# A change to a kernel

A Trainium2 kernel in raw Bass. Each change is traced through the code before it is run; then its result is given, and at the end why.

## The inputs

The reference program's inputs, by name, type and shape:

~~~text
L0_attn_x: float32 [16, 512, 128]
L0_attn_ln1_g: float32 [128]
L0_attn_ln1_b: float32 [128]
L0_attn_WQ: float32 [128, 128]
L0_attn_bQ: float32 [128]
L0_attn_WK: float32 [128, 128]
L0_attn_bK: float32 [128]
L0_attn_WV: float32 [128, 128]
L0_attn_bV: float32 [128]
L0_attn_WO: float32 [128, 128]
L0_attn_bO: float32 [128]
L0_attn_Wg: float32 [128, 128]
L0_attn_bg: float32 [128]
L0_attn_A: float32 [64]
L0_attn_Bw: float32 [128, 64]
L0_attn_Cw: float32 [64, 128]
L0_attn_ln2_g: float32 [128]
L0_attn_ln2_b: float32 [128]
L0_attn_W1: float32 [128, 512]
L0_attn_b1: float32 [512]
L0_attn_W2: float32 [512, 128]
L0_attn_b2: float32 [128]
L0_ffn_norm_weight: float32 [128]
L0_ffn_gate_weight: bfloat16 [8, 128]
L0_ffn_gate_bias: bfloat16 [8]
L0_ffn_mlp1_weight: bfloat16 [8, 256, 128]
L0_ffn_mlp1_bias: bfloat16 [8, 256]
L0_ffn_mlp2_weight: bfloat16 [8, 128, 128]
L0_ffn_mlp2_bias: bfloat16 [8, 128]
~~~

## The kernel

This version passes the check below. Parts that the changes do not touch are left out, as marked.

~~~python
from contextlib import ExitStack
import numpy as np
import concourse.bass as bass
from concourse import mybir
ALU = mybir.AluOpType
ACT = mybir.ActivationFunctionType
AX = mybir.AxisListType
F32 = mybir.dt.float32
BF16 = mybir.dt.bfloat16
B, T, D = 16, 512, 128
P = 128
NT = T // P
H, DH = 16, 8
NPAIR = H // 2
HG = 4
NG = H // HG
NCH = NG * NT
N = 64
DFF = 512
NJ = DFF // P
E, I = 8, 128
VW = 32
NPART = 3
QK = 6 * DH
ROWS = QK + NPART
EPS = 1e-5
LIMIT, ALPHA = 7.0, 1.702
G_LIMIT = float(LIMIT / (1.0 + np.exp(-ALPHA * LIMIT)))
SCALE = float(1.0 / np.sqrt(np.float32(DH)))
NEG = -1e30
TIE = -1e-37
CONSTS = 4
class Signal:
    def __init__(self, sem, per):
        self.sem, self.per = sem, per
def build(nc, a, out):
    with ExitStack() as ctx:
        def sb(name, shape, dt=F32):
            return ctx.enter_context(nc.sbuf_tensor(name, shape, dt))
        def signal(name, per):
            return Signal(ctx.enter_context(nc.semaphore(name)), per)
        ps = ctx.enter_context(nc.psum_tensor("ps", [P, 8, 512], F32))
        def bank(k):
            return ps[:, k, :]
        def bank_t(k):
            return ps[:, k, :].rearrange("p (t d) -> p t d", t=NT)
        def bank_bf(k, part=0):
            return ps[:, k, :].bitcast(BF16)[:, T * part:T * (part + 1)]
        ident = sb("ident", [P, P])
        identb = sb("identb", [P, P], BF16)
        mask = sb("mask", [P, 2, 2 * P], BF16)
        sel = sb("sel", [P, E, P], BF16)
        tie = sb("tie", [P, E, E])
        half = sb("half", [P, NT])
        wq, wk, wv, wo, wg = (sb(n, [P, P]) for n in ("wq", "wk", "wv", "wo", "wg"))
        bw = sb("bw", [P, P])
        cw = sb("cw", [P, P])
        ncw = sb("ncw", [P, P])
        w1 = sb("w1", [P, DFF])
        w2 = sb("w2", [P, NJ, P])
        cols = {n: sb(n, [P, 1]) for n in ("ln1_g", "ln1_b", "bQ", "bK", "ln2_g", "ln2_b")}
        b1c = sb("b1c", [P, NJ])
        acol = sb("acol", [P, 1])
        rows = {n: sb("row_" + n, [P, P]) for n in ("bV", "bg", "b2", "nw")}
        gbias_b = sb("gbias_b", [P, E], BF16)
        gbias = sb("gbias", [P, E])
        gw = sb("gw", [P, E], BF16)
        m1 = sb("m1", [P, E, 2, P], BF16)
        m2 = sb("m2", [P, E, P])
        mb_b = sb("mb_b", [P, E, 2], BF16)
        mbias = sb("mbias", [P, E, 2])
        b2st = sb("b2st", [P, P], BF16)
        xl = sb("xl", [P, 2, NT, D])
        stats = sb("stats", [P, NT, 6])
        mv = sb("mv", [P, NT, 2])
        r1, r1t, vv, vvt, r2, r2t, sq, sqm, rs = (
            sb(n, [P, NT]) for n in ("r1", "r1t", "vv", "vvt", "r2", "r2t", "sq", "sqm", "rs"))
        xn = sb("xn", [P, 2, NT, D])
# ... lines 79 to 89 left out
        qz = [sb(f"qz{i}", [P, NPAIR, T], BF16) for i in range(2)]
        kd = [sb(f"kd{i}", [P, NPAIR, T], BF16) for i in range(2)]
# ... lines 92 to 99 left out
        NPT = 4
# ... lines 101 to 148 left out
        masks_set = signal("masks_set", 1)
# ... lines 150 to 167 left out
        r2_step = signal("r2_step", 4)
# ... lines 169 to 189 left out
        s_ps = signal("s_ps", 2 * NCH)
# ... lines 191 to 242 left out
        spare = {}
        def apart(eng, b):
            if not isinstance(b, int):
                eng.sem_inc(spare[eng], 1)
        def set_spare(eng, name):
            spare[eng] = ctx.enter_context(nc.semaphore(name))
        def done(signal, batch, count=None):
            value = batch * signal.per + (signal.per if count is None else count)
            if isinstance(value, int) and value <= 0:
                return blank_set.sem, 1
            return signal.sem, value
        x_d = a["x"].rearrange("b (t p) d -> b p t d", p=P)
        o_d = out.rearrange("b (t p) d -> b p t d", p=P)
        def row_of(v):
            return v.rearrange("(o d) -> o d", o=1).broadcast_to([P, v.shape[0]])
        def col_of(v, n=1):
            return v.rearrange("(j p) -> p j", j=n)
        WEIGHTS = [
            (wq[:], a["WQ"]), (wk[:], a["WK"]), (bw[:, 0:N], a["Bw"]), (wv[:], a["WV"]), (wg[:], a["Wg"]),
            *((cols[n][:], col_of(a[n])) for n in ("ln1_g", "ln1_b", "bQ", "bK")), (acol[0:N, :], col_of(a["A"])),
            (rows["bV"][:], row_of(a["bV"])), (rows["bg"][:], row_of(a["bg"])), (rows["nw"][:], row_of(a["norm_weight"])),
        ]
        LATER_WEIGHTS = [
            (gw[:], a["gate_weight"].rearrange("e h -> h e")), (gbias_b[:], row_of(a["gate_bias"])),
            (mb_b[:], a["mlp1_bias"].rearrange("e (i s) -> i e s", s=2)), (cw[0:N, :], a["Cw"]), (wo[:], a["WO"]),
            (ncw[N:N + 1, :], a["bO"].rearrange("(o d) -> o d", o=1)),
            *((b2st[E * c:E * (c + 1), :], a["mlp2_bias"]) for c in range(NPART)),
            (w1[:], a["W1"]), (w2[:], a["W2"].rearrange("(j p) d -> p j d", j=NJ)),
            *((cols[n][:], col_of(a[n])) for n in ("ln2_g", "ln2_b")),
            (b1c[:], col_of(a["b1"], NJ)), (rows["b2"][:], row_of(a["b2"])),
        ]
        EXPERTS = [
            (m1raw[:], a["mlp1_weight"].rearrange("e (i s) h -> i e s h", s=2)),
            (m2raw[:], a["mlp2_weight"].rearrange("e h i -> h e i")),
        ]
        BLANKS = [
            (half[:], -0.5), (ident[:], 0.0), (identb[:], 0.0), (bw[:, N:], 0.0), (cw[N:, :], 0.0), (ncw[:], 0.0), (b2st[:], 0.0),
            (mask[:], 0.0), (tie[:], 0.0), (sel[:], 0.0),
        ]
        two_ones = float(np.array([0x3F803F80], np.uint32).view(np.float32)[0])
        LATER_BLANKS = [
            (kd[0][:].rearrange("p n t -> p (n t)").bitcast(F32), two_ones), (cp[:], 0.0), (st[:], 0.0),
        ]
        ONES = [(st[N:N + 1], 1.0), *((va[:, i, :, :, DH:DH + 1], 1.0) for i in range(2))]
        ALL_BLANKS = len(BLANKS) + len(LATER_BLANKS)
        N_MASKS = 3 + NPART
        qk_d = nc.dram_tensor("qk_parts", (2, P, 6, T), BF16, kind="Internal").ap()
        nm_d = nc.dram_tensor("minus_maxima", (NPART * H, T), BF16, kind="Internal").ap()
        def at(tensor, b):
            return tensor[b] if isinstance(b, int) else tensor[bass.ds(b, 1)].rearrange("o p t d -> (o p) t d")
        block = ctx.enter_context(nc.Block())
        def schedule(eng, body):
            for b in range(-2, 2):
                body(b, b % 2)
            with eng.Fori(1, B // 2 - 1) as pair:
                body(2 * pair, 0)
                body(2 * pair + 1, 1)
            for b in range(B - 2, B + 1):
                body(b, b % 2)
        def has(b):
            return not isinstance(b, int) or 0 <= b < B
        def all_set(eng):
            for s, n in ((blank_set, ALL_BLANKS + len(ONES)), (va_set, 1), (ident_set, 2), (weights_in, 16 * len(WEIGHTS)),
                         (later_weights_in, 16 * len(LATER_WEIGHTS)), (consts, CONSTS)):
                eng.wait_ge(s.sem, n)
        def start(b, which):
            return isinstance(b, int) and b == which
        @block.sync
        def _(sp):
            sp.dma_start(xl[:, 0], at(x_d, 0)).then_inc(x_in.sem, 16)
            for dst, src in WEIGHTS:
                sp.dma_start(dst, src).then_inc(weights_in.sem, 16)
            sp.wait_ge(*done(stats_ok, 0))
            sp.dma_start(xl[:, 1], at(x_d, 1)).then_inc(x_in.sem, 16)
            sp.wait_ge(blank_set.sem, len(BLANKS))
            for dst, src in LATER_WEIGHTS:
                sp.dma_start(dst, src, allow_slow_non_contiguous=True).then_inc(later_weights_in.sem, 16)
            def body(b, q):
                if has(b) and has(b + 2):
                    sp.wait_ge(*done(xn_ok, b))
                    sp.dma_start(xl[:, q], at(x_d, b + 2)).then_inc(x_in.sem, 16)
                if has(b - 1):
                    sp.wait_ge(*done(ob_ok, b - 1))
                    sp.dma_start(at(o_d, b - 1), ob[:]).then_inc(out_st.sem, 16)
                if has(b):
                    sp.dma_start(xr[:], at(x_d, b)).then_inc(xr_in.sem, 16)
                if start(b, -2):
                    all_set(sp)
                if has(b + 2):
                    sp.wait_ge(*done(stacks_in, b + 1))
                    for n, parts in enumerate((qp, kp)):
                        sp.wait_ge(*done(qklo_ok, b + 2, n + 1))
                        for first, count in ((0, 3), (3, 2), (5, 1)):
                            src = parts[:, 0:count] if n else \
                                parts[:, 3 - count:4 - count].to_broadcast([P, count, T])
                            sp.dma_start(qk_d[n, :, first:first + count], src).then_inc(qk_out.sem, 16)
                    if start(b, -1):
                        sp.wait_ge(stacks_set.sem, 1)
                    sp.wait_ge(*done(sT_ps, b))
                    sp.wait_ge(*done(qk_out, b + 2))
                    for par in range(2):
                        first = 64 * par
                        for n, dst in enumerate((qz[q][first:first + QK], kd[q][first:first + QK])):
                            src = qk_d[n].rearrange("(p two d) c t -> two (d c) p t", two=2, d=DH)[par]
                            sp.dma_start(dst, src).then_inc(stacks_in.sem, 16)
                if has(b + 1):
                    sp.wait_ge(*done(nmT_ok, b + 1))
                    sp.wait_ge(*done(shift_in, b))
                    sp.dma_start(nm_d, nmT[:]).then_inc(nm_out.sem, 16)
                    sp.wait_ge(*done(nm_out, b + 1))
                    for par in range(2):
                        sp.dma_start(qz[1 - q][64 * par + QK:64 * par + ROWS],
                                     nm_d.rearrange("(r p two) t -> two r p t", r=NPART, two=2)[par]).then_inc(shift_in.sem, 16)
                    sp.wait_ge(*done(xn_ok, b + 1))
                    sp.wait_ge(*done(x1_ok, b))
                    sp.dma_start(xnr[:], xn[:, 1 - q]).then_inc(xn_copied.sem, 16)
                    sp.wait_ge(*done(xc_ok, b + 1))
                    sp.wait_ge(*done(z_ok, b))
                    sp.dma_start(xcr[:], xc[:, 1 - q]).then_inc(xc_copied.sem, 16)
            schedule(sp, body)
            sp.wait_ge(*done(out_st, B - 1))
        @block.tensor
        def _(pe):
            pe.wait_ge(ident_set.sem, 2)
            pe.wait_ge(experts_in.sem, 16 * len(EXPERTS))
            for k in range(6):
                for c in range(4):
                    if k < 4:
                        src = m1raw[:, 2 * k + c // 2, c % 2, :]
                    else:
                        src = m2raw[:, 4 * (k - 4) + c, :]
                    mm = nc.tensor.transpose(bank_bf(k)[:, P * c:P * (c + 1)], src, identb[:])
                mm.then_inc(expert_ps.sem, 1)
            pe.wait_ge(weights_in.sem, 16 * len(WEIGHTS))
            def score_t(b, q, n, par, pr):
                g, j = n // NT, n % NT
                w_q = 2 * P if j < NT - 1 else P
                rows = slice(64 * par, 64 * par + ROWS)
                return nc.tensor.matmul(bank(2 * (n % 2) + par)[:, 2 * P * pr:2 * P * pr + w_q],
                                        kd[q][rows, 2 * g + pr, P * j:P * (j + 1)],
                                        qz[q][rows, 2 * g + pr, P * j:P * j + w_q], start=True, stop=True)
            def score(b, q, n, par, pr):
                g, i = n // NT, n % NT
                lo = 0 if i else P
                rows = slice(64 * par, 64 * par + QK)
                nc.tensor.matmul(bank(4 + par)[:, 2 * P * pr + lo:2 * P * (pr + 1)],
                                 qz[q][rows, 2 * g + pr, P * i:P * (i + 1)],
                                 kd[q][rows, 2 * g + pr, P * (i - 1) + lo:P * (i + 1)], start=pr == 0, stop=False,
                                 skip_group_check=True)
            def score_mask(n, par):
                lo = 0 if n % NT else P
                o = bank(4 + par).rearrange("p (r k) -> p r k", r=2)
                nc.tensor.matmul(o[:, :, lo:], identb[:], mask[:, :, lo:], start=False, stop=True,
                                 skip_group_check=True).then_inc(s_ps.sem, 1)
            def scores(b, q, n, half):
                main, nxt = has(b), has(b + 1)
                if main and half == 0:
                    if n == 0:
                        pe.wait_ge(*done(stacks_in, b))
                        pe.wait_ge(*done(shift_in, b))
                    if n >= 2:
                        pe.wait_ge(*done(exp_ok, b, n - 1))
                    else:
                        pe.wait_ge(*done(hid_ok, b - 1))
                        if isinstance(b, int) and b == 0:
                            for s in (st_ok, qkr_ok, v_ok):
                                pe.wait_ge(*done(s, b + 1))
                if nxt:
                    if n == 0 and half == 0:
                        pe.wait_ge(*done(stacks_in, b + 1))
                        pe.wait_ge(*done(gc_ok, b - 1, E))
                        pe.wait_ge(*done(gpre_ok, b + 1))
                    else:
                        pe.wait_ge(*done(mx_ok, b + 1, 2 * n - 1 + half))
                for pr in range(2):
                    if nxt:
                        score(b + 1, 1 - q, n, half, pr)
                    if main:
                        mm = score_t(b, q, n, 1 - half, pr)
                if main and half == 1:
                    mm.then_inc(sT_ps.sem, 1)
                if nxt:
                    score_mask(n, half)
            def values(b, q, n):
# ... lines 427 to 436 left out
                for c in range(HG):
                    mm = nc.tensor.matmul(ps[32 * c:32 * (c + 1), 6, P * j:P * j + w_q], va[:, q, j, HG * g + c, :],
                                          pt[:, n % NPT, 2 * (c % 2) + c // 2, 0:w_q], start=j == 0, stop=True,
                                          skip_group_check=True)
                mm.then_inc(pv_ps.sem, 1)
            def turn_out(b, g):
                pe.wait_ge(*done(ot_ok, b, g + 1))
                if g == 0:
                    pe.wait_ge(*done(cb_ok, b - 1))
                else:
                    pe.wait_ge(*done(ao_ok, b, g))
                for t in range(NT):
                    mm = nc.tensor.transpose(bank_t(7)[:, t], ot[:, P * t:P * (t + 1)], ident[:])
                mm.then_inc(ott_ps.sem, 1)
            def turn4(k, src):
                for t in range(NT):
                    mm = nc.tensor.transpose(k[:, P * t:P * (t + 1)], src(t), identb[:] if src(t).dtype == BF16 else ident[:])
                return mm
            def body(b, q):
                main, nxt, nx2 = has(b), has(b + 1), has(b + 2)
                def turn_h0():
                    pe.wait_ge(*done(h0_ok, b + 2))
                    if main:
                        pe.wait_ge(*done(exp_ok, b, NCH))
                    else:
                        for s in (st_ok, qkr_ok, v_ok):
                            pe.wait_ge(*done(s, b + 1))
                    turn4(bank(0), lambda t: h0[:, t]).then_inc(hT_ps.sem, 1)
                def project_qk():
                    pe.wait_ge(*done(hT_ok, b + 2))
                    nc.tensor.matmul(bank(1), wq[:], hT[:], start=True, stop=True).then_inc(q_ps.sem, 1)
                    nc.tensor.matmul(bank(2), wk[:], hT[:], start=True, stop=True).then_inc(k_ps.sem, 1)
                def project_uv():
                    nc.tensor.matmul(bank(0), bw[:], hT[:], start=True, stop=True).then_inc(u_ps.sem, 1)
                    for t in range(NT):
                        mm = nc.tensor.matmul(bank_t(3)[:, t], hT[:, P * t:P * (t + 1)], wv[:], start=True, stop=True)
                    mm.then_inc(v_ps.sem, 1)
                if start(b, -2):
                    pe.wait_ge(expert_sb.sem, 6)
# ... lines 476 to 479 left out
                if start(b, -1):
                    all_set(pe)
                    pe.wait_ge(masks_set.sem, N_MASKS)
                for n in range(NCH + 4):
                    if n < NCH:
# ... lines 485 to 499 left out
                if nxt:
                    pe.wait_ge(*done(nm_step, b + 1))
                    apart(pe, b)
                    for t in range(NT):
                        mm = nc.tensor.transpose(bank_bf(5)[0:NPART * H, P * t:P * (t + 1)], nm[:, t].rearrange("p r h -> p (r h)"), identb[:])
                    mm.then_inc(nm_ps.sem, 1)
                    pe.wait_ge(*done(route, b + 1))
                    turn4(bank_bf(5, 1), lambda t: cp[:, t]).then_inc(cT_ps.sem, 1)
                if main:
# ... lines 509 to 511 left out
                    for t in range(NT):
                        mm = nc.tensor.matmul(bank_t(6)[:, t], st[:, q, P * t:P * (t + 1)], ncw[:], start=t == 0, stop=False,
                                              skip_group_check=True)
                    mm.then_inc(cw_ps.sem, 1)
                    pe.wait_ge(*done(ao_ok, b, NG))
                    turn4(bank(7), lambda t: ao[:, t]).then_inc(aoT_ps.sem, 1)
                if nx2:
                    for s in ((nmT_ok, cT_ok) if nxt else ()):
# ... lines 520 to 522 left out
                    for t in range(NT):
                        mm = nc.tensor.matmul(bank_t(5)[:, t], hT[:, P * t:P * (t + 1)], wg[:], start=True, stop=True)
                    mm.then_inc(g_ps.sem, 1)
                def up(e):
                    k = 3 * (e % 2)
# ... lines 528 to 535 left out
                    for s in range(2):
                        nc.tensor.matmul(bank(k + s), m1[:, e, s], nfT[:, q], start=True, stop=True)
                    nc.tensor.matmul(bank(k + 2), sel[:, e], cT[:, q], start=True, stop=True).then_inc(up_ps.sem, 1)
                def down(e):
                    pe.wait_ge(*done(act_ok, b, e + 1))
                    for t in range(NT):
                        mm = nc.tensor.matmul(bank_t(7)[:, t], act_t[:, e % 3, P * t:P * (t + 1)], m2[:, e], start=False,
                                              stop=e == E - 1, skip_group_check=True)
                    mm.then_inc(down_ps.sem, 1)
                def turn_nf():
                    turn4(bank_bf(6), lambda t: nf[:, t]).then_inc(nfT_ps.sem, 1)
                def logits():
                    pe.wait_ge(*done(nfn_ok, b + 2))
                    for t in range(NT):
                        mm = nc.tensor.matmul(bank(6)[:, T // 2 + E * t:T // 2 + E * (t + 1)], nfn[:, P * t:P * (t + 1)], gw[:], start=True, stop=True)
                    mm.then_inc(lg_ps.sem, 1)
                def mlp_up(j):
                    if j == 0:
                        pe.wait_ge(*done(h2T_ok, b))
                    elif j == 1:
                        pe.wait_ge(*done(ga_ok, b, E - 1))
                    elif j == 3:
                        pe.wait_ge(*done(gc_ok, b, E - 1))
                    nc.tensor.matmul(bank((6, 0, 1, 2)[j]), w1[:, P * j:P * (j + 1)], h2T[:], start=True, stop=True).then_inc(w1_ps.sem, 1)
                if main:
                    pe.wait_ge(*done(nfT_ok, b))
# ... lines 562 to 606 left out
        def _(act):
# ... lines 608 to 614 left out
            def body(b, q):
# ... lines 616 to 626 left out
                def cast_x():
                    act.wait_ge(*done(xn_ok, b + 2))
                    act.wait_ge(*done(xc_copied, b))
                    nc.scalar.activation(xc[:, q], xn[:, q], ACT.Copy).then_inc(xc_ok.sem, 1)
                def norm_h(t):
                    act.wait_ge(*done(r2_step, b + 2))
                    act.wait_ge(*done(hT_ps, b + 1))
                    nc.scalar.activation(h0[:, t], xn[:, q, t], ACT.Copy, scale=r2[:, t:t + 1]).then_inc(h0_ok.sem, 1)
                def hT_in():
                    act.wait_ge(*done(hT_ps, b + 2))
                    act.wait_ge(*done(g_ps, b + 1))
                    nc.scalar.activation(hT[:], bank(0), ACT.Identity, bias=cols["ln1_b"][:], scale=cols["ln1_g"][:]).then_inc(hT_ok.sem, 1)
                def qk_in():
                    act.wait_ge(*done(qk_out, b + 1))
                    for n, (signal_ps, dst, bias) in enumerate(((q_ps, qp, "bQ"), (k_ps, kp, "bK"))):
                        act.wait_ge(*done(signal_ps, b + 2))
                        nc.scalar.activation(dst[:, 0], bank(1 + n), ACT.Identity, bias=cols[bias][:]).then_inc(qkhi_ok.sem, 1)
# ... lines 644 to 688 left out
                def nfn_in():
                    act.wait_ge(*done(nfT_ps, b + 2))
                    act.wait_ge(*done(nfT_ok, b + 1))
                    act.wait_ge(*done(lg_ps, b + 1))
                    nc.scalar.activation(nfn[:], bank_bf(6), ACT.Copy).then_inc(nfn_ok.sem, 1)
                if main:
# ... lines 695 to 697 left out
                    for e in range(E):
# ... lines 699 to 703 left out
                        act.wait_ge(*(done(act_ok, b, e - 1) if e >= 2 else done(act_ok, b - 1)))
                        nc.scalar.activation(lin[:, e % 2], bank(3 * (e % 2) + 1), ACT.Identity, bias=mbias[:, e, 1:2]).then_inc(lin_ok.sem, 1)
                        nc.scalar.activation(ga[:, e % 2], bank(3 * (e % 2)), ACT.Gelu_apprx_sigmoid, bias=mbias[:, e, 0:1]).then_inc(ga_ok.sem, 1)
                        if nx2 and e == 3:
                            nfn_in()
                        if e == 6:
                            act.wait_ge(*done(h2T_ps, b))
                            act.wait_ge(*done(w1_ps, b - 1))
                            nc.scalar.activation(h2T[:], bank(6), ACT.Identity, bias=cols["ln2_b"][:], scale=cols["ln2_g"][:]).then_inc(h2T_ok.sem, 1)
                    for j, k in enumerate((6, 0, 1, 2)):
                        act.wait_ge(*done(w1_ps, b, j + 1))
                        if j == 0:
                            act.wait_ge(*done(w2_ps, b - 1))
                        nc.scalar.activation(hid[:, j], bank(k), ACT.Gelu, bias=b1c[:, j:j + 1]).then_inc(hid_ok.sem, 1)
                    act.wait_ge(*done(down_ps, b))
                    act.wait_ge(*done(z_ok, b - 1))
# ... lines 720 to 724 left out
        def _(dve):
            def finish(b, part):
                if part == 0:
                    dve.wait_ge(*done(zth_ok, b))
                    nc.vector.scalar_tensor_tensor(out=zth[:], in0=zth[:], scalar=1.0, in1=z[:], op0=ALU.add, op1=ALU.mult).then_inc(y_ok.sem, 1)
                else:
                    dve.wait_ge(*done(y_ok, b))
                    dve.wait_ge(*done(s_ok, b))
                    nc.vector.scalar_tensor_tensor(out=sres[:], in0=zth[:], scalar=0.5, in1=sres[:], op0=ALU.mult, op1=ALU.mult).then_inc(w_ok.sem, 1)
            def norm_stats(b, q, tiles):
                if tiles[0] == 0:
                    dve.wait_ge(*done(x_in, b))
                    dve.wait_ge(*done(mv_ok, b - 1))
                for t in tiles:
                    bn = nc.vector.bn_stats(stats[:, t], xl[:, q, t])
                bn.then_inc(stats_ok.sem, 1)
            def norm_moments(b):
                dve.wait_ge(*done(stats_ok, b))
                dve.wait_ge(*done(xn_ok, b - 1))
                dve.wait_ge(*done(r2_step, b - 1, 1))
                apart(dve, b)
                for t in range(NT):
                    bn = nc.vector.bn_aggr(mv[:, t], stats[:, t])
                bn.then_inc(mv_ok.sem, 1)
            def norm_x(b, q, tiles):
                if tiles[0] == 0:
                    dve.wait_ge(*done(r1_step, b))
                    dve.wait_ge(*done(xn_copied, b - 2))
                for t in tiles:
                    ts = nc.vector.tensor_scalar(xn[:, q, t], xl[:, q, t], mv[:, t, 0:1], r1[:, t:t + 1], ALU.subtract, ALU.mult)
                ts.then_inc(xn_ok.sem, 1)
            def squares(b, q, tiles):
                if tiles[0] == 0:
                    dve.wait_ge(*done(xc_ok, b))
                    dve.wait_ge(*done(rs_step, b - 1))
                for t in tiles:
                    tr = nc.vector.tensor_tensor_reduce(junk[:, t], xc[:, q, t], xc[:, q, t], 1.0, 0.0, ALU.mult, ALU.add, sq[:, t:t + 1])
                tr.then_inc(sq_ok.sem, 1)
            def norm_f(b, q, tiles):
                if tiles[0] == 0:
                    dve.wait_ge(*done(rs_step, b))
                    dve.wait_ge(*done(nfT_ps, b - 1))
                for t in tiles:
                    ts = nc.vector.scalar_tensor_tensor(out=nf[:, t], in0=xc[:, q, t], scalar=rs[:, t:t + 1], in1=rows["nw"][:],
                                                        op0=ALU.mult, op1=ALU.mult)
                ts.then_inc(nf_ok.sem, 1)
            def route_rank(b):
                dve.wait_ge(*done(lg_ok, b))
                shape = [P, NT, E, E]
                nc.vector.tensor_tensor(dl[:], lg[:].unsqueeze(2).to_broadcast(shape), lg[:].unsqueeze(3).to_broadcast(shape),
                                        ALU.subtract).then_inc(route.sem, 1)
                nc.vector.tensor_reduce(lmax[:], lg[:], AX.X, ALU.max).then_inc(route.sem, 1)
                dve.wait_ge(*done(route, b, 2))
                nc.vector.tensor_tensor(bt[:], dl[:], tie[:].unsqueeze(1).to_broadcast(shape), ALU.is_gt).then_inc(route.sem, 1)
                nc.vector.tensor_tensor(ld[:], lg[:], lmax[:].unsqueeze(2).to_broadcast([P, NT, E]), ALU.subtract).then_inc(route.sem, 1)
                dve.wait_ge(*done(route, b, 4))
                nc.vector.tensor_reduce(rank[:], bt[:], AX.X, ALU.add).then_inc(route.sem, 1)
            def route_mix(b, part):
# ... lines 783 to 788 left out
                elif part == 1:
                    dve.wait_ge(*done(route, b, 7))
                    nc.vector.reciprocal(zr[:], zs[:]).then_inc(route.sem, 1)
                    dve.wait_ge(*done(route, b, 8))
                    nc.vector.tensor_tensor(cmb[:], exs[:], zr[:].unsqueeze(2).to_broadcast([P, NT, E]), ALU.mult).then_inc(route.sem, 1)
                elif part == 2:
                    dve.wait_ge(*done(route, b, 9))
# ... lines 796 to 814 left out
            def later_setup():
                dve.wait_ge(blank_set.sem, ALL_BLANKS)
                dve.wait_ge(va_set.sem, 1)
                for dst, value in ONES:
                    nc.vector.memset(dst, value).then_inc(blank_set.sem, 1)
                dve.wait_ge(later_weights_in.sem, 16 * len(LATER_WEIGHTS))
                nc.vector.tensor_scalar(ncw[0:N, :], cw[0:N, :], -1.0, None, ALU.mult).then_inc(consts.sem, 1)
                nc.vector.tensor_copy(mbias[:, :, 0:1], mb_b[:, :, 0:1]).then_inc(consts.sem, 1)
                nc.vector.tensor_scalar(mbias[:, :, 1:2], mb_b[:, :, 1:2], 1.0, None, ALU.add).then_inc(consts.sem, 1)
                nc.vector.tensor_copy(gbias[:], gbias_b[:]).then_inc(consts.sem, 1)
                all_set(dve)
            def body(b, q):
                main, nxt, nx2 = has(b), has(b + 1), has(b + 2)
                def logits_in():
                    dve.wait_ge(*done(lg_ps, b + 2))
                    dve.wait_ge(*done(route, b + 1))
                    nc.vector.tensor_tensor(lg[:], bank(6)[:, T // 2:T // 2 + NT * E].rearrange("p (t e) -> p t e", e=E),
                                            gbias[:].unsqueeze(1).to_broadcast([P, NT, E]), ALU.add).then_inc(lg_ok.sem, 1)
                def qk_rest():
                    for n, (hi, rest, bias) in enumerate(((qp, qr, "bQ"), (kp, kr, "bK"))):
                        dve.wait_ge(*done(qkhi_ok, b + 2, n + 1))
                        dve.wait_ge(*done(qklo_ok, b + 1, n + 1))
                        nc.vector.scalar_tensor_tensor(out=rest[:], in0=bank(1 + n), scalar=cols[bias][:], in1=hi[:, 0],
                                                       op0=ALU.add, op1=ALU.subtract).then_inc(qkr_ok.sem, 1)
                def v_in():
                    dve.wait_ge(*done(v_ps, b + 2))
                    dve.wait_ge(*done(pv_ps, b))
                    shape = [P, NT, H, DH]
                    nc.vector.tensor_tensor(va[:, q, :, :, 0:DH], bank_t(3).rearrange("p t (h v) -> p t h v", v=DH),
                                            rows["bV"][:].rearrange("p (h v) -> p h v", v=DH).unsqueeze(1).to_broadcast(shape), ALU.add).then_inc(v_ok.sem, 1)
                def recur():
                    dve.wait_ge(*done(u_ps, b + 2))
                    dve.wait_ge(*done(cw_ps, b))
                    nc.vector.tensor_tensor_scan(st[0:N, q], acol[0:N, :].to_broadcast([N, T]), bank(0)[0:N], 0.0, ALU.mult, ALU.add).then_inc(st_ok.sem, 1)
                if nx2 and not main:
                    if start(b, -1):
                        norm_x(b + 2, q, (0, 1))
                        norm_x(b + 2, q, (2, 3))
                    squares(b + 2, q, (0, 1))
                    squares(b + 2, q, (2, 3))
                    if start(b, -2):
                        norm_stats(1, 1, (0, 1))
                        norm_stats(1, 1, (2, 3))
                        norm_moments(1)
                        dve.wait_ge(weights_in.sem, 16 * len(WEIGHTS))
                    norm_f(b + 2, q, (0, 1))
                    norm_f(b + 2, q, (2, 3))
                    if start(b, -2):
                        later_setup()
                    else:
                        dve.wait_ge(masks_set.sem, N_MASKS)
                        route_rank(0)
                    qk_rest()
                    recur()
                    v_in()
                for n in range(NCH + 5):
                    g, i = n // NT, n % NT
                    for pr in range(2):
                        step = 2 * n + pr
                        if nxt and n < NCH:
                            lo = 0 if i else P
                            dve.wait_ge(*done(s_ps, b + 1, step + 1))
                            if n == 0:
                                dve.wait_ge(*done(nm_step, b))
                            src = bank(4 + pr).rearrange("p (r k) -> p r k", r=2)[:, :, lo:]
                            nc.vector.tensor_reduce(mx[:, i, HG * g + pr:HG * (g + 1):2], src, AX.X, ALU.max).then_inc(mx_ok.sem, 1)
                        if has(b - 1) and step in (1, 3):
                            finish(b - 1, step // 2)
                        if nx2 and main:
                            if step in (5, 6):
                                norm_stats(b + 2, q, (0, 1) if step == 5 else (2, 3))
                            if step == 7:
                                norm_moments(b + 2)
                            if step in (12, 13):
                                norm_x(b + 2, q, (0, 1) if step == 12 else (2, 3))
                            if step in (18, 19):
                                squares(b + 2, q, (0, 1) if step == 18 else (2, 3))
                            if step in (27, 29):
                                norm_f(b + 2, q, (0, 1) if step == 27 else (2, 3))
                        if nxt and step in (9, 11, 15, 16):
                            route_mix(b + 1, (9, 11, 15, 16).index(step))
                    if nxt and n == NCH:
                        dve.wait_ge(*done(mx_ok, b + 1))
                        dve.wait_ge(*done(nm_ps, b))
                        nc.vector.tensor_scalar(nm[:, :, 0], mx[:], -1.0, None, ALU.mult).then_inc(nm_step.sem, 1)
                        dve.wait_ge(*done(nm_step, b + 1, 1))
                        nc.vector.scalar_tensor_tensor(out=mr[:], in0=mx[:], scalar=-1.0, in1=nm[:, :, 0], op0=ALU.mult, op1=ALU.subtract).then_inc(nm_step.sem, 1)
                        dve.wait_ge(*done(nm_step, b + 1, 2))
                        nc.vector.tensor_copy(nm[:, :, 1], mr[:]).then_inc(nm_step.sem, 1)
                        dve.wait_ge(*done(nm_step, b + 1, 3))
                        nc.vector.tensor_tensor(nm[:, :, 2], mr[:], nm[:, :, 1], ALU.subtract).then_inc(nm_step.sem, 1)
                    if main and n >= 8 and (n - 8) % NT == 0:
# ... lines 907 to 914 left out
                        nc.vector.tensor_tensor(ao[:, :, HG * DH * g:HG * DH * (g + 1)].rearrange("p t (h v) -> p t h v", v=DH),
                                                o[:, :, :, 0:DH], rz[:].unsqueeze(3).to_broadcast([P, NT, HG, DH]), ALU.mult).then_inc(ao_ok.sem, 1)
                if nx2 and main:
                    qk_rest()
# ... lines 919 to 925 left out
                if nx2:
                    dve.wait_ge(*done(g_ps, b + 2))
                    dve.wait_ge(*done(gth_ok, b + 1))
                    nc.vector.tensor_tensor(gpre[:], bank_t(5), rows["bg"][:].unsqueeze(1).to_broadcast([P, NT, D]), ALU.add).then_inc(gpre_ok.sem, 1)
                if main:
                    def clip(e):
                        dve.wait_ge(*done(lin_ok, b, e + 1))
                        nc.vector.tensor_scalar(lin[:, e % 2], lin[:, e % 2], 1.0 - LIMIT, 1.0 + LIMIT, ALU.max, ALU.min).then_inc(clip_ok.sem, 1)
                    def gate(e):
                        dve.wait_ge(*done(ga_ok, b, e + 1))
                        dve.wait_ge(*(done(act_ok, b, e - 1) if e >= 2 else done(act_ok, b - 1)))
                        nc.vector.scalar_tensor_tensor(out=gc[:, e % 2], in0=ga[:, e % 2], scalar=G_LIMIT, in1=bank(3 * (e % 2) + 2),
                                                       op0=ALU.min, op1=ALU.mult).then_inc(gc_ok.sem, 1)
                    clip(0)
                    for e in range(E):
# ... lines 941 to 952 left out
                        dve.wait_ge(*done(gc_ok, b, e + 1))
                        dve.wait_ge(*(done(down_ps, b, e - 2) if e >= 3 else done(down_ps, b - 1)))
                        dve.wait_ge(*done(clip_ok, b, e + 1))
                        nc.vector.tensor_tensor(act_t[:, e % 3], lin[:, e % 2], gc[:, e % 2], ALU.mult).then_inc(act_ok.sem, 1)
# ... lines 957 to 968 left out
                        if nx2 and e == 4:
                            logits_in()
                elif nx2:
                    logits_in()
                if nx2:
                    dve.wait_ge(*done(nfn_ok, b + 2))
                    nc.vector.tensor_copy(nfT[:, q], nfn[:]).then_inc(nfT_ok.sem, 1)
                    if not start(b, -2):
                        route_rank(b + 2)
                if main:
                    dve.wait_ge(*done(cb_ok, b))
                    dve.wait_ge(*done(xc_copied, b))
                    nc.vector.tensor_tensor(z[:], xcr[:], cb[:], ALU.add).then_inc(z_ok.sem, 1)
                if main:
                    dve.wait_ge(*done(w2_ps, b))
                    dve.wait_ge(*done(x1b_ok, b))
                    dve.wait_ge(*done(ob_ok, b - 1))
                    nc.vector.tensor_tensor(sres[:], bank_t(6), x1b[:], ALU.add).then_inc(s_ok.sem, 1)
            set_spare(dve, "dve_waited")
            schedule(dve, body)
        @block.gpsimd
        def _(pool):
            pool.wait_ge(blank_set.sem, len(BLANKS))
            for m in (ident, identb):
                nc.gpsimd.affine_select(out=m[:], in_=m[:], compare_op=ALU.not_equal, fill=1.0, base=0, pattern=[[-1, P]],
                                        channel_multiplier=1).then_inc(ident_set.sem, 1)
            def masks():
                nc.gpsimd.affine_select(out=mask[:, :, 0:P], in_=mask[:, :, 0:P], compare_op=ALU.is_ge, fill=NEG, base=-1, pattern=[[0, 2], [1, P]],
                                        channel_multiplier=-1).then_inc(masks_set.sem, 1)
                nc.gpsimd.affine_select(out=mask[:, :, P:], in_=mask[:, :, P:], compare_op=ALU.is_ge, fill=NEG, base=0, pattern=[[0, 2], [-1, P]],
                                        channel_multiplier=1).then_inc(masks_set.sem, 1)
                nc.gpsimd.affine_select(out=tie[:], in_=tie[:], compare_op=ALU.is_ge, fill=TIE, base=0, pattern=[[-1, E], [1, E]],
                                        channel_multiplier=0).then_inc(masks_set.sem, 1)
                for c in range(NPART):
                    if c:
                        pool.wait_ge(masks_set.sem, 3 + c)
                    nc.gpsimd.affine_select(out=sel[:], in_=sel[:], compare_op=ALU.not_equal, fill=1.0, base=-E * c, pattern=[[-1, E], [0, P]],
                                            channel_multiplier=1).then_inc(masks_set.sem, 1)
            def inv_root(dst, tmp, src, scale, step, b, first, free):
                for s, sb_, c in free:
                    pool.wait_ge(*done(s, sb_, c))
                apart(pool, b)
                nc.gpsimd.tensor_scalar(tmp, src, scale, EPS, ALU.mult, ALU.add).then_inc(step.sem, 1)
                pool.wait_ge(*done(step, b, first + 1))
                nc.gpsimd.tensor_tensor(dst, tmp, half[:], ALU.pow).then_inc(step.sem, 1)
            def body(b, q):
                main, nxt, nx2 = has(b), has(b + 1), has(b + 2)
                for n in range(NCH + 1):
                    if main and n < NCH:
                        s = n % NPT
                        pool.wait_ge(*done(exp_ok, b, n + 1))
                        apart(pool, b)
                        sel1 = nc.gpsimd.affine_select(out=pt[:, s, :, 0:P], in_=pt[:, s, :, 0:P], compare_op=ALU.is_ge, fill=0.0, base=0,
                                                       pattern=[[0, HG], [1, P]], channel_multiplier=-1)
                        if n % NT < NT - 1:
                            sel1 = nc.gpsimd.affine_select(out=pt[:, s, :, P:], in_=pt[:, s, :, P:], compare_op=ALU.is_ge, fill=0.0, base=-1,
                                                           pattern=[[0, HG], [-1, P]], channel_multiplier=1)
                        sel1.then_inc(pt_ok.sem, 1)
                    if n == 2 and has(b - 1):
                        pool.wait_ge(*done(w_ok, b - 1))
                        pool.wait_ge(*done(xr_in, b - 1))
                        pool.wait_ge(*done(out_st, b - 2))
                        nc.gpsimd.tensor_tensor(ob[:], sres[:], xr[:], ALU.add).then_inc(ob_ok.sem, 1)
                    if nx2 and n == 4:
                        pool.wait_ge(*done(mv_ok, b + 2))
                        inv_root(r1[:], r1t[:], mv[:, :, 1], 1.0, r1_step, b + 2, 0, ((xn_ok, b + 1, None),))
                    if nx2 and n == 6:
                        pool.wait_ge(*done(r1_step, b + 2))
                        nc.gpsimd.tensor_tensor(vv[:], mv[:, :, 1], r1[:], ALU.mult).then_inc(r2_step.sem, 1)
                        pool.wait_ge(*done(r2_step, b + 2, 1))
                        nc.gpsimd.tensor_tensor(vvt[:], vv[:], r1[:], ALU.mult).then_inc(r2_step.sem, 1)
                        pool.wait_ge(*done(r2_step, b + 2, 2))
                        inv_root(r2[:], r2t[:], vvt[:], 1.0, r2_step, b + 2, 2, ((h0_ok, b + 1, None),))
                    if start(b, -2) and n == 10:
                        masks()
                        nc.gpsimd.memset(va[:], 0.0).then_inc(va_set.sem, 1)
                    if start(b, -1) and n == NCH:
                        nc.gpsimd.memset(kd[1][:].rearrange("p n t -> p (n t)").bitcast(F32), two_ones).then_inc(stacks_set.sem, 1)
                    if nx2 and n == 10:
                        pool.wait_ge(*done(sq_ok, b + 2))
                        inv_root(rs[:], sqm[:], sq[:], 1.0 / D, rs_step, b + 2, 0, ((nf_ok, b + 1, None),))
                if nx2:
                    for n, (parts, rest) in enumerate(((qp, qr), (kp, kr))):
                        pool.wait_ge(*done(qkr_ok, b + 2, n + 1))
                        apart(pool, b)
                        nc.gpsimd.tensor_scalar(parts[:, 1], rest[:], 1.0, 0.0, ALU.mult, ALU.add).then_inc(qkmid_ok.sem, 1)
                        pool.wait_ge(*done(qkmid_ok, b + 2, n + 1))
                        nc.gpsimd.tensor_tensor(parts[:, 2], rest[:], parts[:, 1], ALU.subtract).then_inc(qklo_ok.sem, 1)
                if main:
                    pool.wait_ge(*done(mv2_ok, b))
                    inv_root(r3[:], r3t[:], mv2[:, :, 1], 1.0, r3_step, b, 0, ((h2_ok, b - 1, None),))
                    pool.wait_ge(*done(r3_step, b))
                    pool.wait_ge(*done(h2T_ps, b - 1))
                    apart(pool, b)
                    for t in range(NT):
                        ts = nc.gpsimd.tensor_scalar(h2[:, t], x1[:, t], mv2[:, t, 0:1], r3[:, t:t + 1], ALU.subtract, ALU.mult)
                    ts.then_inc(h2_ok.sem, 1)
                    pool.wait_ge(*done(s_ok, b - 1))
                    nc.gpsimd.tensor_tensor(x1b[:], x1[:], rows["b2"][:].unsqueeze(1).to_broadcast([P, NT, D]), ALU.add).then_inc(x1b_ok.sem, 1)
            set_spare(pool, "pool_waited")
            schedule(pool, body)
_NAMES = {
# ... lines 1071 to 1078 left out
def kernel(**inputs):
    import concourse.bacc as bacc
    from concourse.bass_utils import run_bass_kernel_spmd as run
    nc = bacc.Bacc("TRN2", target_bir_lowering=False, num_devices=1)
    arrays, args = {}, {}
    for short, name in _NAMES.items():
        v = np.ascontiguousarray(inputs[name])
        arrays[name] = v
        args[short] = nc.dram_tensor(name, v.shape, mybir.dt.from_np(v.dtype), kind="ExternalInput").ap()
    out = nc.dram_tensor("out", (B, T, D), F32, kind="ExternalOutput").ap()
    build(nc, args, out)
    return run(nc, [arrays], core_ids=[0]).results[0]["out"]
~~~

## The check

Each version is built for the chip and then run in the instruction-level simulator with its race detector on. The run must end, and the outputs must be finite and agree with the reference within bounds. A version can fail by a data race, a semaphore race, a deadlock, NaN or inf, wrong values, a read of memory that it has not written, or a refusal by the build. The simulator fills memory that was never written with NaN and refuses most reads of bytes that still belong to an earlier tile.

## Change 1, to the kernel above

~~~diff
--- before.py
+++ after.py
@@ -23,6 +23,9 @@
 NPART = 3
 QK = 6 * DH
 ROWS = QK + NPART
+QG = 32
+NQ = P // QG
+WIN = P + QG
 EPS = 1e-5
 LIMIT, ALPHA = 7.0, 1.702
 G_LIMIT = float(LIMIT / (1.0 + np.exp(-ALPHA * LIMIT)))
@@ -48,7 +51,8 @@
             return ps[:, k, :].bitcast(BF16)[:, T * part:T * (part + 1)]
         ident = sb("ident", [P, P])
         identb = sb("identb", [P, P], BF16)
-        mask = sb("mask", [P, 2, 2 * P], BF16)
+        edge = sb("edge", [P, 2, 2, QG], BF16)
+        first = sb("first", [P, 2, NQ, P], BF16)
         sel = sb("sel", [P, E, P], BF16)
         tie = sb("tie", [P, E, E])
         half = sb("half", [P, NT])
@@ -277,7 +281,7 @@
         ]
         BLANKS = [
             (half[:], -0.5), (ident[:], 0.0), (identb[:], 0.0), (bw[:, N:], 0.0), (cw[N:, :], 0.0), (ncw[:], 0.0), (b2st[:], 0.0),
-            (mask[:], 0.0), (tie[:], 0.0), (sel[:], 0.0),
+            (edge[:], 0.0), (first[:], 0.0), (tie[:], 0.0), (sel[:], 0.0),
         ]
         two_ones = float(np.array([0x3F803F80], np.uint32).view(np.float32)[0])
         LATER_BLANKS = [
@@ -285,19 +289,14 @@
         ]
         ONES = [(st[N:N + 1], 1.0), *((va[:, i, :, :, DH:DH + 1], 1.0) for i in range(2))]
         ALL_BLANKS = len(BLANKS) + len(LATER_BLANKS)
-        N_MASKS = 3 + NPART
+        N_MASKS = 7 + NPART
         qk_d = nc.dram_tensor("qk_parts", (2, P, 6, T), BF16, kind="Internal").ap()
         nm_d = nc.dram_tensor("minus_maxima", (NPART * H, T), BF16, kind="Internal").ap()
         def at(tensor, b):
             return tensor[b] if isinstance(b, int) else tensor[bass.ds(b, 1)].rearrange("o p t d -> (o p) t d")
         block = ctx.enter_context(nc.Block())
         def schedule(eng, body):
-            for b in range(-2, 2):
-                body(b, b % 2)
-            with eng.Fori(1, B // 2 - 1) as pair:
-                body(2 * pair, 0)
-                body(2 * pair + 1, 1)
-            for b in range(B - 2, B + 1):
+            for b in range(-2, B + 1):
                 body(b, b % 2)
         def has(b):
             return not isinstance(b, int) or 0 <= b < B
@@ -378,22 +377,32 @@
                 g, j = n // NT, n % NT
                 w_q = 2 * P if j < NT - 1 else P
                 rows = slice(64 * par, 64 * par + ROWS)
-                return nc.tensor.matmul(bank(2 * (n % 2) + par)[:, 2 * P * pr:2 * P * pr + w_q],
-                                        kd[q][rows, 2 * g + pr, P * j:P * (j + 1)],
-                                        qz[q][rows, 2 * g + pr, P * j:P * j + w_q], start=True, stop=True)
+                for c in range(NQ):
+                    mm = nc.tensor.matmul(ps[QG * c:QG * (c + 1), 2 * (n % 2) + par, 2 * P * pr:2 * P * pr + w_q],
+                                          kd[q][rows, 2 * g + pr, P * j + QG * c:P * j + QG * (c + 1)],
+                                          qz[q][rows, 2 * g + pr, P * j:P * j + w_q], start=True, stop=True)
+                return mm
             def score(b, q, n, par, pr):
                 g, i = n // NT, n % NT
-                lo = 0 if i else P
                 rows = slice(64 * par, 64 * par + QK)
-                nc.tensor.matmul(bank(4 + par)[:, 2 * P * pr + lo:2 * P * (pr + 1)],
-                                 qz[q][rows, 2 * g + pr, P * i:P * (i + 1)],
-                                 kd[q][rows, 2 * g + pr, P * (i - 1) + lo:P * (i + 1)], start=pr == 0, stop=False,
-                                 skip_group_check=True)
+                w = WIN if i else P
+                for c in range(NQ):
+                    lo = P * (i - 1) + QG * c if i else 0
+                    nc.tensor.matmul(ps[QG * c:QG * (c + 1), 4 + par, w * pr:w * (pr + 1)],
+                                     qz[q][rows, 2 * g + pr, P * i + QG * c:P * i + QG * (c + 1)],
+                                     kd[q][rows, 2 * g + pr, lo:lo + w], start=pr == 0, stop=False,
+                                     skip_group_check=True)
             def score_mask(n, par):
-                lo = 0 if n % NT else P
-                o = bank(4 + par).rearrange("p (r k) -> p r k", r=2)
-                nc.tensor.matmul(o[:, :, lo:], identb[:], mask[:, :, lo:], start=False, stop=True,
-                                 skip_group_check=True).then_inc(s_ps.sem, 1)
+                rows = slice(64 * par, 64 * (par + 1))
+                for c in range(NQ):
+                    if n % NT:
+                        o = ps[QG * c:QG * (c + 1), 4 + par, 0:2 * WIN].rearrange("p (r e k) -> p r e k", r=2, k=QG)[:, :, 0:NQ + 1:NQ]
+                        m = edge[rows, par].unsqueeze(1).to_broadcast([64, 2, 2, QG])
+                    else:
+                        o = ps[QG * c:QG * (c + 1), 4 + par, 0:2 * P].rearrange("p (r k) -> p r k", r=2)
+                        m = first[rows, par, c].unsqueeze(1).to_broadcast([64, 2, P])
+                    mm = nc.tensor.matmul(o, identb[rows, 64 * par:64 * par + QG], m, start=False, stop=True, skip_group_check=True)
+                mm.then_inc(s_ps.sem, 1)
             def scores(b, q, n, half):
                 main, nxt = has(b), has(b + 1)
                 if main and half == 0:
@@ -872,11 +881,11 @@
                     for pr in range(2):
                         step = 2 * n + pr
                         if nxt and n < NCH:
-                            lo = 0 if i else P
+                            w = WIN if i else P
                             dve.wait_ge(*done(s_ps, b + 1, step + 1))
                             if n == 0:
                                 dve.wait_ge(*done(nm_step, b))
-                            src = bank(4 + pr).rearrange("p (r k) -> p r k", r=2)[:, :, lo:]
+                            src = bank(4 + pr)[:, 0:2 * w].rearrange("p (r k) -> p r k", r=2)
                             nc.vector.tensor_reduce(mx[:, i, HG * g + pr:HG * (g + 1):2], src, AX.X, ALU.max).then_inc(mx_ok.sem, 1)
                         if has(b - 1) and step in (1, 3):
                             finish(b - 1, step // 2)
@@ -993,15 +1002,19 @@
                 nc.gpsimd.affine_select(out=m[:], in_=m[:], compare_op=ALU.not_equal, fill=1.0, base=0, pattern=[[-1, P]],
                                         channel_multiplier=1).then_inc(ident_set.sem, 1)
             def masks():
-                nc.gpsimd.affine_select(out=mask[:, :, 0:P], in_=mask[:, :, 0:P], compare_op=ALU.is_ge, fill=NEG, base=-1, pattern=[[0, 2], [1, P]],
-                                        channel_multiplier=-1).then_inc(masks_set.sem, 1)
-                nc.gpsimd.affine_select(out=mask[:, :, P:], in_=mask[:, :, P:], compare_op=ALU.is_ge, fill=NEG, base=0, pattern=[[0, 2], [-1, P]],
-                                        channel_multiplier=1).then_inc(masks_set.sem, 1)
+                for par in range(2):
+                    row = 64 * par
+                    nc.gpsimd.affine_select(out=edge[:, par, 0], in_=edge[:, par, 0], compare_op=ALU.is_ge, fill=NEG, base=row - 1, pattern=[[1, QG]],
+                                            channel_multiplier=-1).then_inc(masks_set.sem, 1)
+                    nc.gpsimd.affine_select(out=edge[:, par, 1], in_=edge[:, par, 1], compare_op=ALU.is_ge, fill=NEG, base=-row, pattern=[[-1, QG]],
+                                            channel_multiplier=1).then_inc(masks_set.sem, 1)
+                    nc.gpsimd.affine_select(out=first[:, par], in_=first[:, par], compare_op=ALU.is_ge, fill=NEG, base=-row, pattern=[[QG, NQ], [-1, P]],
+                                            channel_multiplier=1).then_inc(masks_set.sem, 1)
                 nc.gpsimd.affine_select(out=tie[:], in_=tie[:], compare_op=ALU.is_ge, fill=TIE, base=0, pattern=[[-1, E], [1, E]],
                                         channel_multiplier=0).then_inc(masks_set.sem, 1)
                 for c in range(NPART):
                     if c:
-                        pool.wait_ge(masks_set.sem, 3 + c)
+                        pool.wait_ge(masks_set.sem, 7 + c)
                     nc.gpsimd.affine_select(out=sel[:], in_=sel[:], compare_op=ALU.not_equal, fill=1.0, base=-E * c, pattern=[[-1, E], [0, P]],
                                             channel_multiplier=1).then_inc(masks_set.sem, 1)
             def inv_root(dst, tmp, src, scale, step, b, first, free):
~~~

### Trace

1. The diff, in order.
 - Constants: `QG` = 32, `NQ` = 4, `WIN` = 160.
 - SBUF: `mask` goes; `edge` [128,2,2,32] and `first` [128,2,4,128] come, both BF16.
 - `BLANKS`: one entry replaced by two, so 10 becomes 11.
 - `N_MASKS`: 6 becomes 10.
 - `schedule`: `Fori` removed, range(-2, B+1) in Python.
 - `score_t`: four 32-column matmuls into banks 0 to 3.
 - `score`: four matmuls into bank 4+par, 160 columns per head (128 when i=0).
 - `score_mask`: four matmuls from `edge` or `first`, K=64; `s_ps` on the last.
 - Vector max: reads columns 0:2w of bank 4+pr.
 - GpSimd `masks`: six selects for the new tensors; `sel` waits on 7+c.

2. Space. `mask` took 2·256·2 = 1024 B per partition; `edge` takes 256 B and `first` 2048 B. Growth is 1280 B. The total cannot be formed because declarations are left out.

3. Names. Does another `first` shadow the tensor? The sync body assigns `first = 64 * par`, local to that function; `inv_root` has a parameter `first`, local too. `masks` and `score_mask` assign no `first`, so both take the tensor from `build`. No printed use of `mask` remains.

4. Initial contents. Both new tensors are in `BLANKS`, and GpSimd starts with `pool.wait_ge(blank_set.sem, len(BLANKS))`, now 11. The loop that issues the memsets is left out; `ALL_BLANKS` and `all_set` follow the list lengths.

5. Mask counts. Two trips of three selects give 6, `tie` gives 7, `sel` c=0 gives 8. Before c=1 the wait is 8, before c=2 it is 9, and the end is 10 = `N_MASKS`. Only GpSimd increments it, and each wait needs every increment issued so far, so none can be met early. The tensor engine waits for 10 at b=-1, before the first scores with `nxt` (b+1=0).

6. Mask values. For i>0, query m of group c is at P·i+32c+m and window column k is key P·(i-1)+32c+k. The old masks allowed the query itself and the 127 keys before it, which is m+1 ≤ k ≤ m+128. `edge[:, par, 0]` keeps row-1+k-p ≥ 0; with p=row+m that is k ≥ m+1. `edge[:, par, 1]` keeps k' ≤ m for k'=k-128. Columns 32 to 127 satisfy both bounds for every m in 0..31, so they need no mask. `first` keeps -row+32c-k+p ≥ 0, thus k ≤ 32c+m, correct for i=0.

7. Mask matmul shapes. `rearrange("p (r e k) -> p r e k", r=2, k=QG)` on 320 columns gives e=5, and `0:5:4` picks blocks 0 and 4: output [32,2,2,32]. `edge[rows, par]` is [64,2,32], broadcast to [64,2,2,32]; equal. The stationary slice `identb[rows, 64*par:64*par+32]` is [64,32], and column m selects row 64par+m, the p of step 6. The other rows hold 0 or a finite -1e30 and are multiplied by zero. For i=0 both sides are two heads of 128 columns.

8. Score bounds. i=1, c=0: lo=0, keys 0:160. i=2, c=1: lo=160, keys 160:320. i=3, c=3: lo=352, keys 352:512, exactly T. Heads occupy columns 0:160 and 160:320, inside one 512-column bank. The max reads [128,2,160], or [128,2,128] for i=0: exactly what was written. Every allowed key is present, so the maximum is unchanged.

9. Accumulation bits. Does the start of group c=1 clear the bits of c=0 before its mask is added? The Trainium skill's PSUM page has `first_mm` clear one bank over only the 32-partition quadrants written. Group c writes quadrant c alone. Within it pr=0 starts, pr=1 finds clear bits at 160:320 and overwrites, and the mask adds. The kernel's `values` needs the same: four quadrants start in bank 6 at j=0, and j=1 adds over columns that j=0 wrote.

10. Unstopped columns. The mask's stop=True covers only the edge blocks, leaving columns 32:128 with stop=False. The same page says `last_mm` has no observable effect, and these calls carry `skip_group_check=True`. Values are complete when read.

11. Row tiles. Two row tiles of one tiling mode writing one bank and quadrant at once would collide. In a half, `score` and `score_mask` read rows from 64·half and write bank 4+half; `score_t` reads rows from 64·(1-half) and writes bank 2·(n%2)+(1-half). Among these score matmuls, each bank sees one row tile throughout. The mask's new K=64 stays in the row half of its scores, where the old K=128 mask did not.

12. Operand legality. Outputs start at partitions 0, 32, 64, 96, and inputs at 0 or 64. The tensor-engine page allows row and column tiles to compose. K = 48, 51 and 64 all lie in one 64-row half, and both operands of each matmul begin on the same partition.

13. Completion and reuse. `s_ps` is on the mask for c=3 and `sT_ps` on the `score_t` for c=3, pr=1, half 1. The tensor-engine page says matmuls complete in program order even across tiles, so both cover the earlier pieces. Before n=5, half 1, the wait `2 * n - 1 + half` is 10: maxima steps 0 to 9, the last of them n=4, pr=1 on bank 5. Reuse stays ordered.

14. `score_t` layout. Keys P·j+32c.. land on partitions 32c.., the original rows, with unchanged columns. Each start=True clears bits only, and no later matmul adds to the previous head's columns. Exponentials see the old layout.

15. Unrolling. The loop covered pairs 1 to B//2-2, b = 2..13; the new range covers -2..16 once each, with q=b%2 as before. `done` gets integers with the same per-batch values; `start` and `b == 0` still match once. `apart` emits nothing for integers, and no printed wait uses the spare semaphores. At b=7 the `mx_ok` wait and the tensor engine's increments keep the old cumulative totals. No wait loses its increment.

16. Weighing. The riskiest new access is the partial mask over four quadrants of bank 4+par; it is closed by `start=pr==0` acting per quadrant and by the single row half per bank. Residual doubt lies in the unseen memset loop, the SBUF total and the builder's acceptance of 64-by-32 tiles. The forecast is a pass.

Verdict before the run: it passes the check (chance of passing: 83 in 100).

### Result

The version passed the check. It also gave the right result on a Trainium2 chip.

## Why change 1 passed

A near version failed with a data race:

~~~text
RaceCondition: Serialization hazard (Pool instruction with Q7 core 4 reading SBUF partitions 64-79 then Pool instruction with Q7 core 0 reading SBUF partitions 64-79): the earlier instruction is Pool instruction #13 and engine Pool is only synchronized with Pool instructions through #12 when the current instruction issues; two Q7 cores both reading, or both writing, the same 16 SBUF partitions at the same time can corrupt data and hang the Pool engine (seen on trn2 hardware). Make the Pool engine wait for the earlier instruction's completion before it issues the current one.
Earlier instruction:
[cut]
~~~

From that version to this one:

~~~diff
--- before.py
+++ after.py
@@ -52,6 +52,6 @@
         ident = sb("ident", [P, P])
         identb = sb("identb", [P, P], BF16)
-        edge = sb("edge", [P, 2, QG], BF16)
-        first = sb("first", [P, NQ, P], BF16)
+        edge = sb("edge", [P, 2, 2, QG], BF16)
+        first = sb("first", [P, 2, NQ, P], BF16)
         sel = sb("sel", [P, E, P], BF16)
         tie = sb("tie", [P, E, E])
@@ -398,8 +398,8 @@
                     if n % NT:
                         o = ps[QG * c:QG * (c + 1), 4 + par, 0:2 * WIN].rearrange("p (r e k) -> p r e k", r=2, k=QG)[:, :, 0:NQ + 1:NQ]
-                        m = edge[rows].unsqueeze(1).to_broadcast([64, 2, 2, QG])
+                        m = edge[rows, par].unsqueeze(1).to_broadcast([64, 2, 2, QG])
                     else:
                         o = ps[QG * c:QG * (c + 1), 4 + par, 0:2 * P].rearrange("p (r k) -> p r k", r=2)
-                        m = first[rows, c].unsqueeze(1).to_broadcast([64, 2, P])
+                        m = first[rows, par, c].unsqueeze(1).to_broadcast([64, 2, P])
                     mm = nc.tensor.matmul(o, identb[rows, 64 * par:64 * par + QG], m, start=False, stop=True, skip_group_check=True)
                 mm.then_inc(s_ps.sem, 1)
@@ -1003,11 +1003,11 @@
                                         channel_multiplier=1).then_inc(ident_set.sem, 1)
             def masks():
-                for base in (0, 64):
-                    r = slice(base, base + 64)
-                    nc.gpsimd.affine_select(out=edge[r, 0], in_=edge[r, 0], compare_op=ALU.is_ge, fill=NEG, base=-1, pattern=[[1, QG]],
+                for par in range(2):
+                    row = 64 * par
+                    nc.gpsimd.affine_select(out=edge[:, par, 0], in_=edge[:, par, 0], compare_op=ALU.is_ge, fill=NEG, base=row - 1, pattern=[[1, QG]],
                                             channel_multiplier=-1).then_inc(masks_set.sem, 1)
-                    nc.gpsimd.affine_select(out=edge[r, 1], in_=edge[r, 1], compare_op=ALU.is_ge, fill=NEG, base=0, pattern=[[-1, QG]],
+                    nc.gpsimd.affine_select(out=edge[:, par, 1], in_=edge[:, par, 1], compare_op=ALU.is_ge, fill=NEG, base=-row, pattern=[[-1, QG]],
                                             channel_multiplier=1).then_inc(masks_set.sem, 1)
-                    nc.gpsimd.affine_select(out=first[r], in_=first[r], compare_op=ALU.is_ge, fill=NEG, base=0, pattern=[[QG, NQ], [-1, P]],
+                    nc.gpsimd.affine_select(out=first[:, par], in_=first[:, par], compare_op=ALU.is_ge, fill=NEG, base=-row, pattern=[[QG, NQ], [-1, P]],
                                             channel_multiplier=1).then_inc(masks_set.sem, 1)
                 nc.gpsimd.affine_select(out=tie[:], in_=tie[:], compare_op=ALU.is_ge, fill=TIE, base=0, pattern=[[-1, E], [1, E]],
~~~

The riskiest place is `masks()`, where the select instructions run one after another with no wait until `sel`. They stay safe because every new operand starts at partition 0: `edge[:, par, 0]`, `edge[:, par, 1]` and `first[:, par]`. In a Pool compute instruction the Q7 cores are counted from the operand's start partition (a settled fact; the message shows it), so partitions 64-79 always belong to core 4 and each core meets its own partitions in order. The earlier Pool selects, such as `ident`, also start at 0.

The near version used `r = slice(base, base + 64)`. With base 64, core 0 reads partitions 64-79, while a full-height instruction before it reads them with core 4. The message names exactly that order, core 4 and then core 0, with Pool synchronized only through #12. Instruction #13 is likely the `ALU.pow` of `inv_root` for `r2`: the waits before it reach its predecessor, and no wait for it precedes the selects. The message as printed does not name the lines.

The masks keep their values: `base=row - 1` equals the near version's -1 with partitions counted from 64. `edge[rows, par]` and `first[rows, par, c]` then read only the matching half.

The trace in hindsight. The forecast was right. Recounted: `BLANKS` has 11 entries, `N_MASKS` is 10, growth is 1280 B, and the last window ends at 512. Steps 9 and 11 close the PSUM risks, with one quadrant per group and one row half per bank. The gap is the Pool side: step 5 counts the selects' increments but does not ask which Q7 core serves which partitions, and step 16 ranks a PSUM access as riskiest, so the line that the near version broke went untested. Steps 4 and 16 rested on the unseen memset loop; step 2 could form no SBUF total. The pass settles both for this build, and the acceptance of 64-by-32 tiles.

To carry over. Where a change adds back-to-back Pool instructions, compare the start partitions of their operands: where two operands that are both read, or both written, overlap in partitions, different starts put different Q7 cores on the same 16 partitions, and that needs a wait or an explicit drain between the instructions, or a common start.
